# A change to a kernel

A Trainium2 kernel in raw Bass. Each change is traced through the code before it is run; then its result is given, and at the end why.

## The inputs

From the reference program:

~~~python
kernel_name = 'mk_xattn_ffn_d1_seqx_r4_8a6e81'
~~~

The reference program's inputs, by name, type and shape:

~~~text
x: float32 [16, 256, 256]
ctx_768: float32 [16, 77, 192]
L0_xattn_Wq: float32 [256, 512]
L0_xattn_Wk: float32 [192, 512]
L0_xattn_Wv: float32 [192, 512]
L0_xattn_Wo: float32 [512, 256]
L0_xattn_bo: float32 [256]
L0_ffn_wqkv: float32 [2, 256, 1536]
L0_ffn_q_scale: float32 [2, 64]
L0_ffn_k_scale: float32 [2, 64]
L0_ffn_wo: float32 [2, 512, 256]
L0_ffn_ln_g: float32 [2, 256]
L0_ffn_ln_b: float32 [2, 256]
L0_ffn_w1: float32 [2, 256, 1364]
L0_ffn_b1: float32 [2, 1364]
L0_ffn_w2: float32 [2, 682, 256]
L0_ffn_b2: float32 [2, 256]
~~~

## The kernel

This version passes the check below. Parts that the changes do not touch are left out, as marked.

~~~python
from contextlib import ExitStack
import numpy as np
import concourse.bass as bass
from concourse import mybir
F32 = mybir.dt.float32
F32R = mybir.dt.float32r
ALU = mybir.AluOpType
ACT = mybir.ActivationFunctionType
AX = mybir.AxisListType
P = 128
SEQS, T, D = 16, 256, 256
NT = T // P
KC = D // P
HEADS, DH = 8, 64
INNER = HEADS * DH
IC = INNER // P
CTX, CD = 77, 192
LAYERS = 2
ITEMS = LAYERS * SEQS
HID = int(D * 4 * 2 / 3)
FC = -(-HID // P)
# ... lines 22 to 24 left out
QKV = 3 * INNER
# ... lines 26 to 37 left out
WEIGHT = {name: n + 1 for n, name in enumerate(
    ["xq", "xk", "xv", "xo", "wo0", "w20", "q0", "k0", "v0", "w10a", "w10b", "w10c", "q1", "k1", "v1", "wo1", "w11a", "w11b", "w11c", "w21"])}
def rope_tables():
    half = np.arange(0, DH, 2, dtype=np.float32)
    freq = np.arange(T, dtype=np.float32)[:, None] * (1.0 / 10000.0 ** (half / DH))[None, :]
    base = (half + 0.4 * DH) / (1.4 * DH)
# ... lines 44 to 49 left out
    for j, s in enumerate((q, k)):
# ... lines 51 to 57 left out
    return np.eye(P, dtype=np.float32)
# ... lines 59 to 71 left out
def build(nc, x, ctx_in, xwq, xwk, xwv, xwo, xbo, wqkv, qsc, ksc, wo, lng, lnb, w1, b1, w2, b2, rope, mask, ident, out):
    ctx = ExitStack()
    with ctx:
        def sb(name, shape, dt=F32, where=ctx):
            return where.enter_context(nc.sbuf_tensor(name, shape, dt))
        def sem(name):
            return ctx.enter_context(nc.semaphore(name))
        y_dram = nc.dram_tensor("y_state", (SEQS, P, NT, D), F32, kind="Internal").ap()
        x1_dram = nc.dram_tensor("x1_state", (SEQS, P, NT, D), F32, kind="Internal").ap()
        pb = ctx.enter_context(nc.psum_tensor("pb", [P, 8, 512], F32))
        ones_at = sb("ones_at", [P, P])
        id_f = ones_at[:]
        mask_t = sb("mask_t", [P, 2, P])
        half_neg = sb("half_neg", [P, 2 * HEADS])
        eps_t = sb("eps_t", [P, NT])
        cos_t = sb("cos_t", [P, LAYERS, NT, 2, DH])
        sin_t = sb("sin_t", [P, LAYERS, NT, 2, DH])
        b2_t = sb("b2_t", [P, D])
        b1_t = sb("b1_t", [P, LAYERS, 2, FC])
        lng_t = sb("lng_t", [P, LAYERS, KC])
        lnb_t = sb("lnb_t", [P, LAYERS, KC])
        wqkv_hi = sb("wqkv_hi", [P, KC, QKV], F32R)
        wqkv_lo = sb("wqkv_lo", [P, KC, QKV], F32R)
        wo_hi = sb("wo_hi", [P, IC, D], F32R)
        wo_lo = sb("wo_lo", [P, IC, D], F32R)
# ... lines 97 to 100 left out
        raw_a = sb("raw_a", [P, KC * QKV])
        raw_b = sb("raw_b", [P, (IC + FC) * D])
        xk_raw = raw_a[:, 2 * KC * INNER:3 * KC * INNER].rearrange("p (c n) -> p c n", c=2)
        xv_raw = raw_b[:, 0:2 * INNER].rearrange("p (c n) -> p c n", c=2)
# ... lines 105 to 110 left out
        X = ExitStack()
        rope_raw = sb("rope_raw", [P, 2, NT, 2, DH], where=X)
        bo_t = sb("bo_t", [P, D], where=X)
        sc_t = sb("sc_t", [P, LAYERS, 2, 2, DH], where=X)
        xq_hi = sb("xq_hi", [P, KC, INNER], F32R, X)
        xq_lo = sb("xq_lo", [P, KC, INNER], F32R, X)
# ... lines 117 to 120 left out
        xq_t = sb("xq_t", [P, 2, IC, T], where=X)
        xk_t = sb("xk_t", [P, 2, IC, GCTX], where=X)
        x_v = sb("x_v", [P, 2, INNER], where=X)
# ... lines 124 to 128 left out
        xo_hi = sb("xo_hi", [P, IC, D], F32R, X)
        xo_lo = sb("xo_lo", [P, IC, D], F32R, X)
        xo_hi_t = sb("xo_hi_t", [P, IC, T], F32R, X)
        xo_lo_t = sb("xo_lo_t", [P, IC, T], F32R, X)
        x_b = sb("x_b", [P, 2, NT, D], where=X)
        xk_hi = sb("xk_hi", [P, 2, INNER], F32R, X)
        xk_lo = sb("xk_lo", [P, 2, INNER], F32R, X)
        xv_hi = sb("xv_hi", [P, 2, INNER], F32R, X)
        xv_lo = sb("xv_lo", [P, 2, INNER], F32R, X)
# ... lines 138 to 142 left out
        r_cos = sb("r_cos", [P, NT, 2 * INNER], where=L)
        r_sin = sb("r_sin", [P, NT, 2 * INNER], where=L)
# ... lines 145 to 147 left out
        qk_t = sb("qk_t", [P, 2, IC, T], where=L)
        v_t = sb("v_t", [P, 2, NT, INNER], where=L)
# ... lines 150 to 154 left out
        o_hi = sb("o_hi", [P, IC, T], F32R, L)
        o_lo = sb("o_lo", [P, IC, T], F32R, L)
# ... lines 157 to 169 left out
        qk_sq = sb("qk_sq", [P, 2 * INNER], where=L)
# ... lines 171 to 175 left out
        id_in, const_in = sem("id_in"), sem("const_in")
        raw_a_in, raw_b_in = sem("raw_a_in"), sem("raw_b_in")
        xq_in, xk_in, xv_in, bo_in = sem("xq_in"), sem("xk_in"), sem("xv_in"), sem("bo_in")
        w_hi, w_lo = sem("w_hi"), sem("w_lo")
# ... lines 180 to 186 left out
        x_norm = sem("x_norm")
# ... lines 188 to 191 left out
        x_pq, x_pk, x_pv = sem("x_pq"), sem("x_pk"), sem("x_pv")
        x_cq, x_ck, x_cv = sem("x_cq"), sem("x_ck"), sem("x_cv")
# ... lines 194 to 216 left out
        CONSTS = 0
# ... lines 218 to 232 left out
        def l_iterations(eng, run, between):
            for layer in range(LAYERS):
# ... lines 235 to 257 left out
            return LAST_CHUNKS if is_last(n) else list(range(FC))
        def place(n, m):
            return gate_chunks(n).index(m)
        def gates_of(n, m, share):
            order = gate_chunks(n)
            return max([k + 1 for k in range(place(n, m)) if share[order[k]] == share[m]], default=0)
        QKV_PLACE = {(0, 1): 1, (0, 0): 2, (0, 2): 3, (1, 0): 4, (1, 1): 5, (1, 2): 6}
        W1_BANK = [4, 0, 1, 2, 4, 0]
        GL_PLACE = [m % 3 for m in range(FC)]
        S_BANK = [3, 4, 3, 4, 3, 4]
        PT_BANK = [5, 7, 5, 7, 5, 2]
        QT_BANK = [5, 4, 1, 2]
        FIRST_BANK = {(0, 0): 4, (0, 1): 5, (0, 2): 2, (1, 0): 2, (1, 1): 3, (1, 2): 4}
        def is_first(n):
            return isinstance(n, int) and n == 0
        def qkv_bank(a, t, part):
            return FIRST_BANK[t, part] if is_first(a) else part
        def xt_bank(n):
            return 4 if is_first(n) else 3
        def heads_of(u):
            return range(u // 2 * 4 + u % 2, u // 2 * 4 + 4, 2) if u < 4 else range(u % 2, HEADS, 2)
        def layer_of(n, layer):
            return n // SEQS if isinstance(n, int) else layer
        def seq_of(n, layer):
            return n % SEQS if isinstance(n, int) else n[0] * 2 + (n[1] - layer * SEQS)
        def shifted(t):
            whole = t[:]
            return bass.AP(tensor=whole.tensor, offset=whole.offset, ap=[list(whole.ap[0]), [T + 1, KC], [1, T]])
        h_f = h_n[:].rearrange("p t d -> p (t d)").rearrange("p (c t) -> p c t", c=KC)
# ... lines 287 to 293 stand in the diff
            def load_c(group):
                if group:
                    sp.wait_ge(c_rest, group)
                sp.dma_start(c_raw[:], ctx_in[:, :, group * GCTX:(group + 1) * GCTX].rearrange("c p n -> p c n")).then_inc(c_load, 16)
            def load_kv(w, to, done):
                sp.dma_start(to, w.rearrange("(c p) n -> p c n", p=P)).then_inc(done, 16)
            load_x(0)
            sp.dma_start(ones_at[:], ident).then_inc(id_in, 16)
            sp.dma_start(raw_a[:, 0:KC * INNER].rearrange("p (c n) -> p c n", c=KC),
                         xwq.rearrange("(c p) n -> p c n", p=P)).then_inc(xq_in, 16)
            load_kv(xwk, xk_raw, xk_in)
            load_c(0)
            load_kv(xwv, xv_raw, xv_in)
            load_x(1)
# ... lines 308 to 330 stand in the diff
                sp.dma_start(raw_b[:, IC * D:(IC + FC) * D].rearrange("p (c n) -> p c n", c=FC),
                             w2[layer].rearrange("(c p) n -> p c n", p=P)).then_inc(raw_b_in, 16)
            def load_qkv(layer):
                sp.dma_start(raw_a[:].rearrange("p (c n) -> p c n", c=KC),
                             wqkv[layer].rearrange("(c p) n -> p c n", p=P)).then_inc(raw_a_in, 16)
            def load_w1(layer):
                sp.dma_start(raw_a[:, 0:KC * W1C * P].rearrange("p (c n) -> p c n", c=KC),
                             w1[layer].rearrange("(c p) n -> p c n", p=P)).then_inc(raw_a_in, 16)
            def run_x(g):
# ... lines 340 to 347 stand in the diff
                    sp.wait_ge(x_res1, d + 1)
                    sp.dma_start(one(x1_dram, d), x1_x).then_inc(x1_store, 16)
                    sp.wait_ge(y_norm, d + 1)
                    sp.dma_start(one(y_dram, d), y_x).then_inc(y_store, 16)
                if g == SEQS:
                    sp.wait_ge(pe_xt, 1)
                    sp.dma_start(x_cur[:], one(y_dram, 1)).then_inc(cur_load, 16)
                if g < SEQS - 2:
                    sp.wait_ge(x_norm, a + 1)
# ... lines 357 to 364 stand in the diff
                if g == 6:
                    sp.wait_ge(w_lo, WEIGHT["v0"])
                    load_w1(0)
                if g == SEQS - 1:
                    sp.wait_ge(y_store, 16 * (SEQS - 2))
                    sp.wait_ge(x_pv, SEQS)
                    sp.dma_start(x_cur[:], one(y_dram, 0)).then_inc(cur_load, 16)
                    sp.dma_start(x_res[:], one(y_dram, 0)).then_inc(res_load, 16)
                    sp.wait_ge(w_lo, WEIGHT["w10c"])
                    load_qkv(1)
            x_iterations(run_x)
            second, third = slice(TAIL, 2 * TAIL), slice(2 * TAIL + 1, 3 * TAIL + 1)
            rest = slice(TAIL, 2 * TAIL + 1)
            def tail_weights(layer):
                if layer == 0:
                    sp.wait_ge(w_lo, WEIGHT["w20"])
                else:
                    sp.wait_ge(w21_lo, 2)
                sp.dma_start(w2_hi[rest, FC - 1].bitcast(F32), w2_lo[rest, FC - 1].bitcast(F32)).then_inc(tail_w, 16)
            def tail_hi(d):
                sp.wait_ge(dve_hghi, at(d, FC, place(d, FC - 1) + 1))
                sp.dma_start(hg_hi[second, FC - 1].bitcast(F32), hg_hi[0:TAIL, FC - 1].bitcast(F32)).then_inc(tail_load, 16)
            def tail_lo(d):
                sp.wait_ge(pool_hglo, at(d, FC, place(d, FC - 1) + 1))
                sp.dma_start(hg_hi[third, FC - 1].bitcast(F32), hg_lo[0:TAIL, FC - 1].bitcast(F32)).then_inc(tail_load, 16)
            tail_weights(0)
            sp.wait_ge(x1_store, 16 * SEQS)
            sp.wait_ge(y_store, 16 * SEQS)
# ... lines 393 to 396 left out
            def run_l(g, layer=None):
# ... lines 398 to 403 left out
                if c is not None:
# ... lines 405 to 408 left out
                    if isinstance(g, int) and g == SEQS:
                        sp.wait_ge(w_lo, WEIGHT["v1"])
                        load_w1(1)
                    if layer_of(c, layer) == LAYERS - 1:
# ... lines 413 to 417 left out
                if d is not None:
# ... lines 419 to 421 left out
                    dst = out_rows if layer_of(d, layer) == LAYERS - 1 else y_dram
                    sp.dma_start(one(dst, seq_of(d, layer)), x2[:, 1 - par]).then_inc(x2_store[1 - par], 16)
# ... lines 424 to 427 left out
        def _(pe):
            def bank(b):
                return pb[:, b]
            def split_product(dst, pairs):
                for n, (s_hi, s_lo, m_hi, m_lo) in enumerate(pairs):
                    for k, (s, m) in enumerate(((s_hi, m_hi), (s_hi, m_lo), (s_lo, m_hi))):
                        mm = pe.matmul(dst, s, m, start=(n == 0 and k == 0),
# ... lines 435 to 446 left out
            def x_turn(a):
                pe.wait_ge(x_norm, at(a, 1, 1))
                if later(a):
                    pe.wait_ge(x_cq, at(plus(a, -1), 2, 1))
                for c in range(KC):
                    for t in range(NT):
                        mm = pe.transpose(pb[:, 4, c * T + t * P:c * T + t * P + P], xn[:, t, c * P:c * P + P], id_f)
                mm.then_inc(x_tr, 1)
            def x_scores(b, par, t):
                if t == 0:
                    pe.wait_ge(x_cq, at(b, 2, 2))
                    pe.wait_ge(x_ck, IC * (b // GROUP + 1))
# ... lines 459 to 475 left out
            def x_values(b, par, t):
                if t == 0:
                    pe.wait_ge(x_cv, at(b, 1, 1))
# ... lines 479 to 486 left out
            def x_out(a, d):
                if isinstance(d, int) and d == 0:
                    pe.wait_ge(w_lo, WEIGHT["xo"])
                pe.wait_ge(x_ohi, at(d, 2, 2))
                pe.wait_ge(x_olo, at(d, 2, 2))
                for t in range(NT):
                    rows = slice(t * P, t * P + P)
                    mm = split_product(pb[:, 1, t * D:t * D + D],
                                       [(xo_hi_t[:, c, rows], xo_lo_t[:, c, rows], xo_hi[:, c], xo_lo[:, c])
                                        for c in range(IC)])
                mm.then_inc(x_wo, 1)
            def x_queries(a, half):
                if half == 0:
                    pe.wait_ge(x_thi, at(a, 1, 1))
                    pe.wait_ge(x_tlo, at(a, 1, 1))
                for c in (2 * half, 2 * half + 1):
                    cols = slice(c * P, c * P + P)
                    mm = split_product(pb[:, 4 + half, (c % 2) * T:(c % 2) * T + T],
                                       [(xq_hi[:, k, cols], xq_lo[:, k, cols], xn_hi[:, k], xn_lo[:, k])
                                        for k in range(KC)])
                mm.then_inc(x_pq, 1)
            def over_context(dst, pairs):
                for k, (s, m) in enumerate(pairs):
                    mm = pe.matmul(dst, s, m, start=(k == 0), stop=(k == 4))
                return mm
            def x_keys(group, c, b):
                pe.wait_ge(c_rest, group + 1)
                u, cols = group % 2, slice(c * P, c * P + P)
                over_context(pb[:, b, 0:GCTX], [(xk_hi[:, 0, cols], c_hi[:, u, 0]), (xk_hi[:, 0, cols], c_lo[:, u]),
                                                (xk_lo[:, 0, cols], c_hi[:, u, 0]), (xk_hi[:, 1, cols], c_hi[:, u, 1]),
                                                (xk_lo[:, 1, cols], c_hi[:, u, 1])]).then_inc(x_pk, 1)
            def x_values_of(a):
                if a == 0:
                    pe.wait_ge(w_lo, WEIGHT["xv"])
                u, cols = a // GROUP % 2, slice(a % GROUP * CTX, (a % GROUP + 1) * CTX)
                over_context(pb[0:CTX, 7, :], [(c_hi[:, u, 0, cols], xv_hi[:, 0]), (c_hi[:, u, 0, cols], xv_lo[:, 0]),
                                               (c_lo[:, u, cols], xv_hi[:, 0]), (c_hi[:, u, 1, cols], xv_hi[:, 1]),
                                               (c_hi[:, u, 1, cols], xv_lo[:, 1])]).then_inc(x_pv, 1)
            FIRST_KEYS = [2, 3, 1, 6]
            def run_x(g):
                a, b, d, par = x_roles(g)
                was = 1 - par
                if g == 0:
                    idle_products(8, 7)
                    x_turn(0)
                    idle_products(13, 7)
                    pe.wait_ge(w_lo, WEIGHT["xq"])
                    x_queries(0, 0)
                    x_queries(0, 1)
# ... lines 536 to 543 stand in the diff
                if a is not None:
                    x_queries(a, 0)
                if g == SEQS + 1:
                    project(0, None, 1, 2)
# ... lines 548 to 553 stand in the diff
                if b is not None:
                    x_scores(b, was, 1)
                    x_probs(b, 0)
                if g == SEQS:
                    pe.wait_ge(xt_zero, 1)
                    pe.wait_ge(w_lo, WEIGHT["w10c"])
                    project(0, None, 0, 1)
                if a is not None:
                    x_values_of(a)
                    x_queries(a, 1)
                if b is not None:
                    if d is not None:
                        pe.wait_ge(x_res1, at(d, 1, 1))
                    x_probs(b, 1)
                if next_keys(a):
                    x_keys(*next_keys(a), 6)
                if b is not None:
                    if g == SEQS:
                        project(0, None, 0, 0)
                        pe.wait_ge(x_exp, at(b, XUNITS, XUNITS))
                        project(0, None, 0, 2)
                    x_probs(b, 2)
                    x_probs(b, 3)
                    if g == SEQS:
                        project(0, None, 1, 0)
                        project(0, None, 1, 1)
                if a is not None and a < SEQS - 1:
                    x_turn(a + 1)
                if b is not None:
                    if next_keys(a):
                        pe.wait_ge(x_ck, IC + a)
                    if a is not None:
                        pe.wait_ge(x_cv, at(a, 1, 1))
                    for t in range(NT):
                        x_values(b, was, t)
            def project(a, d, t, part):
                b = qkv_bank(a, t, part)
                if t == 0 and isinstance(a, int) and a == SEQS:
                    pe.wait_ge(w_lo, WEIGHT["qkv"[part] + "1"])
# ... lines 593 to 610 left out
                cols = slice(part * INNER, part * INNER + INNER)
# ... lines 612 to 689 left out
            def feed(c, d, k):
# ... lines 691 to 704 left out
                for t in range(NT):
                    rows = slice(t * P, t * P + P)
                    for j, (s, m) in enumerate(products):
# ... lines 708 to 711 left out
            def out_product(c, half):
                pe.wait_ge(dve_olo, at(c, 2, half + 1))
                if half == 0 and isinstance(c, int) and c == SEQS:
                    pe.wait_ge(wo1_lo, 1)
                for t in range(NT):
                    rows = slice(t * P, t * P + P)
                    for k in (2 * half, 2 * half + 1):
                        for j, (s, m) in enumerate(((o_hi, wo_hi), (o_hi, wo_lo), (o_lo, wo_hi))):
                            mm = pe.matmul(pb[:, 6, t * D:t * D + D], s[:, k, rows], m[:, k],
                                           start=(k == 0 and j == 0 and t == 0), stop=(k == IC - 1 and j == 2 and t == NT - 1))
                if half:
# ... lines 723 to 846 left out
        def _(act):
            def split_hi(name, src, dst):
                nc.scalar.activation(dst, src, ACT.Copy).then_inc(w_hi, 1)
            def layer_weights(g):
                if g == 2:
                    act.wait_ge(raw_b_in, 32)
                    split_hi("wo0", raw_b[:, 0:IC * D].rearrange("p (c n) -> p c n", c=IC), wo_hi[:])
                if g == 3:
                    split_hi("w20", raw_b[:, IC * D:].rearrange("p (c n) -> p c n", c=FC), w2_hi[:])
                if 4 <= g < 7:
                    act.wait_ge(raw_a_in, 32)
                    cols = slice((g - 4) * INNER, (g - 3) * INNER)
                    split_hi("qkv"[g - 4] + "0", raw_a[:].rearrange("p (c n) -> p c n", c=KC)[:, :, cols], wqkv_hi[:, :, cols])
                if 8 <= g < 11:
                    act.wait_ge(raw_a_in, 48)
                    chunks = slice((g - 8) * 4, min((g - 7) * 4, W1C))
                    split_hi("w10" + "abc"[g - 8], raw_a[:, 0:KC * W1C * P].rearrange(
                        "p (c m n) -> p c m n", c=KC, n=P)[:, :, chunks], w1_hi[:, :, chunks])
            def c_round(group):
                act.wait_ge(c_load, 16 * (group + 1))
                if group >= 2:
                    act.wait_ge(x_pv, GROUP * (group - 1))
                nc.scalar.activation(c_hi[:, group % 2], c_raw[:], ACT.Copy).then_inc(c_rounded, 1)
            def x_turned(a):
                act.wait_ge(x_tr, at(a, 1, 1))
                nc.scalar.activation(xn_hi[:].rearrange("p c t -> p (c t)"), pb[:, 4], ACT.Copy).then_inc(x_thi, 1)
            def copy_keys(group, c, b):
                act.wait_ge(x_pk, IC * group + c + 1)
                nc.scalar.activation(xk_t[:, group % 2, c], pb[:, b, 0:GCTX], ACT.Copy).then_inc(x_ck, 1)
            def x_exps(b, u):
                act.wait_ge(x_max, at(b, XUNITS, u + 1))
                if later(b):
                    act.wait_ge(x_ptr, at(plus(b, -1), XUNITS, u + 1))
                for k in range(4):
                    e = nc.scalar.activation(x_p[:, u, k, :], pb[:, 2 + u % 2, k * P:k * P + CTX], ACT.Exp,
                                             bias=x_nm[:, u, k:k + 1], scale=1.0, accum_out=x_sum[:, u, k:k + 1])
                e.then_inc(x_exp, 1)
            def x_probs_copy(b, u):
                act.wait_ge(x_ptr, at(b, XUNITS, u + 1))
                nc.scalar.activation(x_pt[0:CTX, u].rearrange("p k n -> p (k n)"), pb[0:CTX, u % 2],
                                     ACT.Copy).then_inc(x_ptc, 1)
            def x_queries_copy(a, par, half):
                act.wait_ge(x_pq, at(a, 2, half + 1))
                nc.scalar.activation(xq_t[:, par, 2 * half:2 * half + 2].rearrange("p c t -> p (c t)"), pb[:, 4 + half],
                                     ACT.Copy, scale=DH ** -0.5).then_inc(x_cq, 1)
            def x_values_copy(a, par):
                act.wait_ge(x_pv, at(a, 1, 1))
                nc.scalar.activation(x_v[0:CTX, par], pb[0:CTX, 7], ACT.Copy).then_inc(x_cv, 1)
# ... lines 895 to 903 stand in the diff
                    act.wait_ge(xv_in, 16)
                    split_hi("xv", xv_raw, xv_hi[:])
                    x_queries_copy(0, 0, 0)
# ... lines 907 to 923 stand in the diff
                if g == SEQS:
                    x_hi(0)
                if b is not None:
                    x_exps(b, 2)
                    x_exps(b, 3)
                if g == SEQS:
                    square(0, 0, 1)
                    square(0, 0, 0)
                if b is not None:
                    x_probs_copy(b, 0)
                    x_probs_copy(b, 1)
                if g == SEQS:
                    copy_v(0, 0, 0)
                if a is not None:
                    x_values_copy(a, par)
                if next_keys(a):
                    copy_keys(*next_keys(a), 6)
                if b is not None:
                    x_probs_copy(b, 2)
                    x_probs_copy(b, 3)
                if a is not None:
                    x_queries_copy(a, par, 1)
                if a is not None and a < SEQS - 1:
                    x_turned(a + 1)
                if g == SEQS:
                    square(0, 1, 0)
                    square(0, 1, 1)
                if g == SEQS + 1:
# ... lines 952 to 957 left out
            def x_hi(n):
                act.wait_ge(pe_xt, at(n, 1, 1))
                dst = shifted(xt_hi)
                nc.scalar.activation(dst, pb[:, xt_bank(n)].rearrange("p (c t) -> p c t", c=KC), ACT.Copy).then_inc(act_xhi, 1)
            def square(a, t, part):
# ... lines 963 to 967 left out
                nc.scalar.activation(qk_sq[:, part * INNER:part * INNER + INNER], pb[:, qkv_bank(a, t, part)], ACT.Square).then_inc(act_sq, 1)
# ... lines 969 to 971 left out
            def scale_h(c, layer):
                act.wait_ge(pe_ht, at(c, 1, 1))
                ly = layer_of(c, layer)
                for k in range(KC):
                    nc.scalar.activation(h_f[:, k], pb[:, 3, k * T:k * T + T], ACT.Identity,
                                         bias=lnb_t[:, ly, k:k + 1], scale=lng_t[:, ly, k:k + 1]).then_inc(act_h, 1)
            def gelu(c, m, layer):
# ... lines 979 to 985 left out
                if m < FC - 1:
                    e = nc.scalar.activation(gl[:, m % 3], pb[:, w, T:2 * T], ACT.Gelu, bias=b1_t[:, ly, 1, m:m + 1])
                else:
                    e = nc.scalar.activation(gl[0:TAIL, m % 3], pb[TAIL_G:TAIL_G + TAIL, w, 0:T], ACT.Gelu,
                                             bias=b1_t[TAIL_G:TAIL_G + TAIL, ly, 1, m:m + 1])
# ... lines 991 to 1016 left out
            def next_weights(g, m):
                if not isinstance(g, int):
                    return
                if g == SEQS - 1 and m < 3:
                    act.wait_ge(raw_a_in, 64)
                    act.wait_ge(pe_qkv, 6 * SEQS)
                    cols = slice(m * INNER, m * INNER + INNER)
                    split_hi("qkv"[m] + "1", raw_a[:].rearrange("p (c n) -> p c n", c=KC)[:, :, cols], wqkv_hi[:, :, cols])
                if g == SEQS + 2 and m == 0:
                    act.wait_ge(pe_w2, SEQS)
                    split_hi("w21", raw_b[:, IC * D:].rearrange("p (c n) -> p c n", c=FC), w2_hi[:])
# ... lines 1028 to 1088 left out
            def between(g):
                if g == SEQS + 1:
                    act.wait_ge(raw_b_in, 64)
                    act.wait_ge(pe_wo, SEQS)
                    split_hi("wo1", raw_b[:, 0:IC * D].rearrange("p (c n) -> p c n", c=IC), wo_hi[:])
                elif g == SEQS + 2:
                    act.wait_ge(raw_a_in, 80)
                    act.wait_ge(pe_w1, FC * SEQS)
                    for k in range(3):
                        chunks = slice(4 * k, min(4 * k + 4, W1C))
                        split_hi("w11" + "abc"[k], raw_a[:, 0:KC * W1C * P].rearrange(
# ... lines 1100 to 1103 left out
        def _(dve):
            def split_lo(name, src, hi, lo):
                dve.wait_ge(w_hi, WEIGHT[name])
                nc.vector.tensor_tensor(lo, src, hi.bitcast(F32), ALU.subtract).then_inc(w_lo, 1)
# ... lines 1108 to 1122 left out
            def x_normed(a, par):
# ... lines 1124 to 1130 left out
                e.then_inc(x_norm, 1)
# ... lines 1132 to 1147 left out
            def layer_weights(g):
                if g == 2:
                    split_lo("wo0", raw_b[:, 0:IC * D].rearrange("p (c n) -> p c n", c=IC), wo_hi[:], wo_lo[:])
                if g == 3:
                    split_lo("w20", raw_b[:, IC * D:].rearrange("p (c n) -> p c n", c=FC), w2_hi[:], w2_lo[:])
                if 4 <= g < 7:
                    cols = slice((g - 4) * INNER, (g - 3) * INNER)
                    split_lo("qkv"[g - 4] + "0", raw_a[:].rearrange("p (c n) -> p c n", c=KC)[:, :, cols],
                             wqkv_hi[:, :, cols], wqkv_lo[:, :, cols])
                if 8 <= g < 11:
                    chunks = slice((g - 8) * 4, min((g - 7) * 4, W1C))
                    split_lo("w10" + "abc"[g - 8], raw_a[:, 0:KC * W1C * P].rearrange(
                        "p (c m n) -> p c m n", c=KC, n=P)[:, :, chunks], w1_hi[:, :, chunks], w1_lo[:, :, chunks])
                if g == 12:
                    dve.wait_ge(const_in, CONSTS)
                    for layer in range(LAYERS):
                        for j, tab in enumerate((cos_t, sin_t)):
                            nc.vector.tensor_tensor(
                                tab[:, layer].rearrange("p t j d -> p t (j d)"),
                                rope_raw[:, j].rearrange("p t j d -> p t (j d)"),
                                sc_t[:, layer, j].rearrange("p j d -> p (j d)").unsqueeze(1).broadcast_to([P, NT, 2 * DH]),
                                ALU.mult).then_inc(const_made, 1)
            def c_rests(group):
                u = group % 2
                dve.wait_ge(c_rounded, group + 1)
                nc.vector.tensor_tensor(c_lo[:, u], c_raw[:, 0], c_hi[:, u, 0].bitcast(F32), ALU.subtract)
                nc.vector.tensor_tensor(c_hi[DH:P, u, 1], c_raw[DH:P, 1], c_hi[DH:P, u, 1].bitcast(F32),
                                        ALU.subtract).then_inc(c_rest, 1)
            def x_residual(d, par):
                dve.wait_ge(x_wo, at(d, 1, 1))
                dve.wait_ge(x_bias, at(d, 1, 1))
                if later(d):
                    dve.wait_ge(x1_store, at(plus(d, -1), 16, 16))
                nc.vector.tensor_tensor(x1_x.rearrange("p t d -> p (t d)"), pb[:, 1],
                                        x_b[:, par].rearrange("p t d -> p (t d)"), ALU.add).then_inc(x_res1, 1)
            def y_stats(d):
                dve.wait_ge(x_res1, at(d, 1, 1))
                for t in range(NT):
                    e = nc.vector.bn_stats(x_st[:, 1, t], x1_x[:, t])
                e.then_inc(y_bst, 1)
            def y_normed(d):
                dve.wait_ge(y_rst, at(d, 1, 1))
                dve.wait_ge(y_bmv, at(d, 1, 1))
                if later(d):
                    dve.wait_ge(y_store, at(plus(d, -1), 16, 16))
                for t in range(NT):
                    e = nc.vector.tensor_scalar(y_x[:, t], x1_x[:, t], x_mv[:, 1, t, 0:1], x_rs[:, 1, t:t + 1],
                                                ALU.subtract, ALU.mult)
                e.then_inc(y_norm, 1)
            def x_out_lo(b, k):
                dve.wait_ge(x_ohi, at(b, 2, k + 1))
                hi = xo_hi_t[:, 2 * k:2 * k + 2].rearrange("p c t -> p (c t)")
                nc.vector.tensor_tensor(xo_lo_t[:, 2 * k:2 * k + 2].rearrange("p c t -> p (c t)"), pb[:, 6 + k],
                                        hi.bitcast(F32), ALU.subtract).then_inc(x_olo, 1)
            def run_x(g):
                a, b, d, par = x_roles(g)
                ahead = a is not None and a < SEQS - 1
                if g == 0:
# ... lines 1206 to 1223 stand in the diff
                    x_maxes(b, 1)
                    x_inverse_sums(b, 0)
                if ahead:
                    x_stats(a + 1, 1 - par)
                if b is not None:
                    x_inverse_sums(b, 1)
                    x_norm_probs(b, 0)
                if g == SEQS + 1:
                    squares(0, 1)
                    clamp(0, 1)
                if d is not None:
                    x_residual(d, par)
                    y_stats(d)
                if g == SEQS:
                    x_lo(0)
                if b is not None:
# ... lines 1240 to 1245 stand in the diff
                    x_inverse_sums(b, 2)
                if d is not None:
                    aggregate(x_mv[:, 1], x_st[:, 1], y_bst, y_bmv, d)
                if b is not None:
                    x_norm_probs(b, 2)
                if ahead:
                    x_normed(a + 1, 1 - par)
# ... lines 1253 to 1258 stand in the diff
                if ahead:
                    x_turned_lo(a + 1)
                if g == SEQS:
                    dve.wait_ge(const_made, 2 * LAYERS)
                    dve.wait_ge(x_bias, SEQS)
                    rotate(0, 0, 0)
                    squares(0, 0)
                    clamp(0, 0)
                if d is not None and d < SEQS - 1:
                    y_normed(d)
                if g == SEQS:
                    rotate(0, 1, 0)
                if b is not None:
                    x_out_lo(b, 0)
                    x_out_lo(b, 1)
            def residual(c):
                dve.wait_ge(pe_wo, at(c, 1, 1))
                dve.wait_ge(res_load, at(c, 16, 16))
                if later(c):
                    dve.wait_ge(pool_x1b, at(plus(c, -1), 1, 1))
                nc.vector.tensor_tensor(x1[:, :, 0:3:2], pb[:, 6].rearrange("p (t c n) -> p t c n", t=NT, c=KC),
                                        x_res[:].rearrange("p t (c n) -> p t c n", c=KC), ALU.add).then_inc(dve_x1, 1)
            def stats_h(c):
                dve.wait_ge(shift_load, at(c, 48, 48))
                for t in range(NT):
                    e = nc.vector.bn_stats(l_st[:, t], x1[:, t, 0:2].rearrange("p c n -> p (c n)"))
                e.then_inc(dve_bst, 1)
                aggregate(l_mv, l_st, dve_bst, dve_bmv, c)
# ... lines 1287 to 1308 left out
            def rotate(a, t, layer):
                dve.wait_ge(act_sq, at(a, 4, 2 * t + 2))
                ly = layer_of(a, layer)
                half = DH // 2
                first = qkv_bank(a, t, 0)
                qk = pb[:, first:first + 2].rearrange("p j (h d) -> p j h d", d=DH)
                for j in range(2):
                    nc.vector.tensor_tensor(r_cos[:, t, j * INNER:j * INNER + INNER].rearrange("p (h d) -> p h d", d=DH),
                                            qk[:, j], cos_t[:, ly, t, j].unsqueeze(1).broadcast_to([P, HEADS, DH]), ALU.mult)
                for s in range(2):
                    o = r_sin[:, t].rearrange("p (j h d) -> p j h d", j=2, d=DH)[:, :, :, s * half:s * half + half]
                    i = qk[:, :, :, half - s * half:DH - s * half]
                    w = sin_t[:, ly, t, :, s * half:s * half + half].unsqueeze(2).broadcast_to([P, 2, HEADS, half])
                    e = nc.vector.tensor_tensor(o, i, w, ALU.mult)
                e.then_inc(dve_rope, 1)
            def maxes(b, j):
                heads = 2 if j < 4 else 4
                keys = 512 // heads
                m = mask_t[:].rearrange("p a n -> p (a n)")[:, 2 * P - keys:]
# ... lines 1328 to 1346 left out
            def gate(c, m, layer):
# ... lines 1348 to 1352 left out
                nc.vector.scalar_tensor_tensor(out=hg[0:rows, m], in0=pb[0:rows, W1_BANK[m], 0:T],
                                               scalar=b1_t[0:rows, ly, 0, m:m + 1], in1=gl[0:rows, m % 3],
# ... lines 1355 to 1371 left out
            def next_qkv(g, part):
                if isinstance(g, int) and g == SEQS - 1:
                    cols = slice(part * INNER, part * INNER + INNER)
                    split_lo("qkv"[part] + "1", raw_a[:].rearrange("p (c n) -> p c n", c=KC)[:, :, cols],
# ... lines 1376 to 1487 left out
                    residual(b)
            def between(g):
                if g == 2:
                    dve.wait_ge(zero_made, 1)
            x_iterations(run_x)
            l_iterations(dve, run_l, between)
        @block.gpsimd
        def _(pool):
            nc.gpsimd.memset(half_neg[:], -0.5).then_inc(norm_made, 1)
            nc.gpsimd.memset(eps_t[:], EPS).then_inc(norm_made, 1)
            pool.wait_ge(norm_made, 2)
            def deviation(var, eps_out, out, n, s_in, s_in_v, s_eps, s_out):
                pool.wait_ge(s_in, s_in_v)
                nc.gpsimd.tensor_tensor(eps_out, var, eps_t[:], ALU.add).then_inc(s_eps, 1)
                pool.wait_ge(s_eps, at(n, 1, 1))
                nc.gpsimd.tensor_tensor(out, eps_out, half_neg[:, 0:NT], ALU.pow).then_inc(s_out, 1)
            def x_bias_rows(a, par):
                pool.wait_ge(x_load[par], of_parity(a))
                nc.gpsimd.tensor_tensor(x_b[:, par], x_in[:, par], bo_t[:].unsqueeze(1).broadcast_to([P, NT, D]),
                                        ALU.add).then_inc(x_bias, 1)
            def run_x(g):
                a, b, d, par = x_roles(g)
                if g == 0:
                    deviation(x_mv[:, 0, :, 1], x_ve[:, 0], x_rs[:, 0], 0, x_bmv, 1, x_eps, x_rst)
                if d is not None and d < SEQS - 2:
                    pool.wait_ge(x_res1, d + 1)
                    x_bias_rows(d + 2, par)
                if a is not None and a < SEQS - 1:
# ... lines 1516 to 1521 stand in the diff
                    pool.wait_ge(x_pv, SEQS)
                    nc.gpsimd.memset(xt_hi[:, T:T + 1].bitcast(F32), 0.0)
                    nc.gpsimd.memset(xt_lo[:, T:T + 1].bitcast(F32), 0.0).then_inc(xt_zero, 1)
                if g == SEQS + 1:
                    rotated(0, 1)
                if d is not None:
                    deviation(x_mv[:, 1, :, 1], x_ve[:, 1], x_rs[:, 1], d, y_bmv, d + 1, y_eps, y_rst)
                if g == SEQS:
                    rotated(0, 0)
            def inverse_norms(a, t):
                pool.wait_ge(dve_cl, at(a, NT, t + 1))
                nc.gpsimd.tensor_tensor(n_inv[:, t], n_cl[:, t], half_neg[:], ALU.pow).then_inc(pool_inv, 1)
            def add_parts(a, t):
                pool.wait_ge(dve_rope, at(a, NT, t + 1))
                nc.gpsimd.tensor_tensor(r_cos[:, t], r_cos[:, t], r_sin[:, t], ALU.add).then_inc(pool_sum, 1)
            def norm_qk(a, t):
                pool.wait_ge(pool_inv, at(a, NT, t + 1))
                pool.wait_ge(pool_sum, at(a, NT, t + 1))
                rows = r_cos[:, t].rearrange("p (h d) -> p h d", d=DH)
                nc.gpsimd.tensor_tensor(rows, rows, n_inv[:, t].unsqueeze(2).broadcast_to([P, 2 * HEADS, DH]),
                                        ALU.mult).then_inc(pool_qk, 1)
            def rotated(a, t):
                add_parts(a, t)
                inverse_norms(a, t)
                norm_qk(a, t)
            def kept_rows(c, d, layer):
                pool.wait_ge(dve_x1, at(c, 1, 1))
                if d is not None:
                    pool.wait_ge(dve_x2, at(d, 1, 1))
                if layer_of(c, layer) == LAYERS - 1:
                    pool.wait_ge(orig_load, at(plus(c, -SEQS), 16, 16))
                    more = x_orig[:].rearrange("p t (c n) -> p t c n", c=KC)
                else:
                    more = b2_t[:].rearrange("p (c n) -> p c n", c=KC).unsqueeze(1).broadcast_to([P, NT, KC, P])
# ... lines 1556 to 1562 left out
            def next_wo():
                pool.wait_ge(w_hi, WEIGHT["wo1"])
                nc.gpsimd.tensor_tensor(wo_lo[:], raw_b[:, 0:IC * D].rearrange("p (c n) -> p c n", c=IC), wo_hi[:].bitcast(F32),
                                        ALU.subtract).then_inc(wo1_lo, 1)
            def next_w1(k):
                chunks = slice(4 * k, min(4 * k + 4, W1C))
                pool.wait_ge(w_hi, WEIGHT["w11" + "abc"[k]])
                nc.gpsimd.tensor_tensor(w1_lo[:, :, chunks], raw_a[:, 0:KC * W1C * P].rearrange(
                    "p (c m n) -> p c m n", c=KC, n=P)[:, :, chunks], w1_hi[:, :, chunks].bitcast(F32),
                    ALU.subtract).then_inc(w11_lo, 1)
            def next_w2(half):
                chunks = slice(3 * half, 3 * half + 3)
                pool.wait_ge(w_hi, WEIGHT["w21"])
                nc.gpsimd.tensor_tensor(w2_lo[:, chunks], raw_b[:, IC * D:].rearrange("p (c n) -> p c n", c=FC)[:, chunks],
# ... lines 1577 to 1609 left out
def kernel(x, ctx_768, L0_xattn_Wq, L0_xattn_Wk, L0_xattn_Wv, L0_xattn_Wo, L0_xattn_bo, L0_ffn_wqkv, L0_ffn_q_scale,
# ... lines 1611 to 1619 left out
    b1 = np.asarray(L0_ffn_b1)
    w1_p = np.zeros((LAYERS, D, W1C, P), w1.dtype)
    b1_p = np.zeros((LAYERS, P, 2, FC), b1.dtype)
    for m in range(FC):
        n = P if m < FC - 1 else TAIL
        for part in range(2):
            src = slice(part * HID + m * P, part * HID + m * P + n)
            chunk, to = (2 * m + part, 0) if m < FC - 1 else (W1C - 1, part * TAIL_G)
            w1_p[:, :, chunk, to:to + n] = w1[:, :, src]
            b1_p[:, to:to + n, part, m] = b1[:, src]
# ... lines 1630 to 1633 left out
    for row in (HID + TAIL, HID + 2 * TAIL + 1):
        w2[LAYERS - 1, row] = np.asarray(L0_ffn_b2)[LAYERS - 1]
    by_channel = lambda v: np.ascontiguousarray(np.asarray(v).reshape(LAYERS, KC, P).transpose(0, 2, 1))
# ... lines 1637 to 1640 left out
    arrays = {
# ... lines 1642 to 1644 left out
        "wqkv": np.asarray(L0_ffn_wqkv), "qsc": np.asarray(L0_ffn_q_scale), "ksc": np.asarray(L0_ffn_k_scale),
        "wo": np.asarray(L0_ffn_wo), "lng": by_channel(L0_ffn_ln_g), "lnb": by_channel(L0_ffn_ln_b),
        "w1": w1_p.reshape(LAYERS, D, W1C * P), "b1": b1_p,
        "w2": w2, "b2": np.asarray(L0_ffn_b2)[0],
        "rope": rope_tables(), "mask": masks(), "ident": identity(),
# ... lines 1650 to 1652 left out
    for name, a in arrays.items():
        arrays[name] = a = np.ascontiguousarray(a)
        args.append(nc.dram_tensor(name, a.shape, mybir.dt.from_np(a.dtype), kind="ExternalInput").ap())
    args.append(nc.dram_tensor("out", (SEQS, T, D), F32, kind="ExternalOutput").ap())
# ... lines 1657 to 1659 left out
~~~

## The check

Each version is built for the chip and then run in the instruction-level simulator with its race detector on. The run must end, and the outputs must be finite and agree with the reference within bounds. A version can fail by a data race, a semaphore race, a deadlock, NaN or inf, wrong values, a read of memory that it has not written, or a refusal by the build. The simulator fills memory that was never written with NaN and refuses most reads of bytes that still belong to an earlier tile.

## Change 1, to the kernel above

~~~diff
--- before.py
+++ after.py
@@ -287,7 +287,6 @@
         block = ctx.enter_context(nc.Block())
         @block.sync
         def _(sp):
-            nonlocal CONSTS
             def load_x(n):
                 par = (n if isinstance(n, int) else n[1]) % 2
                 sp.dma_start(x_in[:, par], one(x_rows, index(n))).then_inc(x_load[par], 16)
@@ -308,23 +307,25 @@
             sp.dma_start(bo_t[:], xbo.partition_broadcast(P)).then_inc(bo_in, 16)
             sp.dma_start(raw_a[:, KC * INNER:KC * INNER + IC * D].rearrange("p (c n) -> p c n", c=IC),
                          xwo.rearrange("(c p) n -> p c n", p=P)).then_inc(raw_a_in, 16)
-            consts = [
-                (mask_t[:], mask),
-                (rope_raw[:], rope),
-                (b2_t[:], b2.partition_broadcast(P)),
-            ]
-            for layer in range(LAYERS):
-                consts.append((b1_t[:, layer], b1[layer]))
-                consts.append((lng_t[:, layer], lng[layer]))
-                consts.append((lnb_t[:, layer], lnb[layer]))
-                for j, s in enumerate((qsc, ksc)):
-                    consts.append((sc_t[:, layer, 0, j], s[layer].partition_broadcast(P)))
-                    for half in range(2):
-                        consts.append((sc_t[:, layer, 1, j, half * 32:half * 32 + 32],
-                                       s[layer, 32 - half * 32:64 - half * 32].partition_broadcast(P)))
-            for dst, src in consts:
-                sp.dma_start(dst, src).then_inc(const_in, 16)
-            CONSTS = 16 * len(consts)
+            def load_consts():
+                nonlocal CONSTS
+                consts = [
+                    (mask_t[:], mask),
+                    (rope_raw[:], rope),
+                    (b2_t[:], b2.partition_broadcast(P)),
+                ]
+                for layer in range(LAYERS):
+                    consts.append((b1_t[:, layer], b1[layer]))
+                    consts.append((lng_t[:, layer], lng[layer]))
+                    consts.append((lnb_t[:, layer], lnb[layer]))
+                    for j, s in enumerate((qsc, ksc)):
+                        consts.append((sc_t[:, layer, 0, j], s[layer].partition_broadcast(P)))
+                        for half in range(2):
+                            consts.append((sc_t[:, layer, 1, j, half * 32:half * 32 + 32],
+                                           s[layer, 32 - half * 32:64 - half * 32].partition_broadcast(P)))
+                for dst, src in consts:
+                    sp.dma_start(dst, src).then_inc(const_in, 16)
+                CONSTS = 16 * len(consts)
             def load_b(layer):
                 sp.dma_start(raw_b[:, 0:IC * D].rearrange("p (c n) -> p c n", c=IC),
                              wo[layer].rearrange("(c p) n -> p c n", p=P)).then_inc(raw_b_in, 16)
@@ -340,8 +341,6 @@
                 a, b, d, par = x_roles(g)
                 if g == 0:
                     load_c(1)
-                    sp.wait_ge(w_lo, WEIGHT["xv"])
-                    load_b(0)
                 if g in (GROUP, 2 * GROUP):
                     load_c(g // GROUP + 1)
                 if d is not None:
@@ -357,8 +356,12 @@
                     sp.wait_ge(x_bias, a + 1)
                     load_x(a + 2)
                 if g == 0:
+                    sp.wait_ge(w_lo, WEIGHT["xv"])
+                    load_b(0)
+                if g == 1:
                     sp.wait_ge(w_lo, WEIGHT["xo"])
                     load_qkv(0)
+                    load_consts()
                 if g == 4:
                     sp.wait_ge(w_lo, WEIGHT["w20"])
                     load_b(1)
@@ -536,8 +539,8 @@
                     pe.wait_ge(w_lo, WEIGHT["xk"])
                     for c in range(IC):
                         x_keys(0, c, FIRST_KEYS[c])
+                    x_turn(1)
                     x_values_of(0)
-                    x_turn(1)
                     return
                 if b is not None:
                     x_scores(b, was, 0)
@@ -548,6 +551,7 @@
                 if d is not None:
                     x_out(a, d)
                 if g == 1:
+                    pe.wait_ge(x_cv, 1)
                     idle_products(12, 7)
                 if g == SEQS:
                     turn_x(0)
@@ -895,9 +899,9 @@
             def run_x(g):
                 a, b, d, par = x_roles(g)
                 if g == 0:
-                    x_turned(0)
                     act.wait_ge(xq_in, 16)
                     split_hi("xq", raw_a[:, 0:KC * INNER].rearrange("p (c n) -> p c n", c=KC), xq_hi[:])
+                    x_turned(0)
                     act.wait_ge(xk_in, 16)
                     split_hi("xk", xk_raw, xk_hi[:])
                     c_round(0)
@@ -907,17 +911,18 @@
                     x_queries_copy(0, 0, 1)
                     for c in range(IC):
                         copy_keys(0, c, (2, 3, 1, 6)[c])
+                    x_turned(1)
                     x_values_copy(0, 0)
-                    x_turned(1)
-                    act.wait_ge(raw_a_in, 16)
-                    split_hi("xo", raw_a[:, KC * INNER:KC * INNER + IC * D].rearrange("p (c n) -> p c n", c=IC), xo_hi[:])
-                    c_round(1)
                     return
                 if b is not None:
                     x_exps(b, 0)
                     x_exps(b, 1)
                 if a is not None:
                     x_queries_copy(a, par, 0)
+                if g == 1:
+                    c_round(1)
+                    act.wait_ge(raw_a_in, 16)
+                    split_hi("xo", raw_a[:, KC * INNER:KC * INNER + IC * D].rearrange("p (c n) -> p c n", c=IC), xo_hi[:])
                 layer_weights(g)
                 if g in (GROUP, 2 * GROUP):
                     c_round(g // GROUP + 1)
@@ -1206,18 +1211,15 @@
                     x_stats(0, 0)
                     aggregate(x_mv[:, 0], x_st[:, 0], x_bst, x_bmv, 0)
                     x_normed(0, 0)
+                    split_lo("xq", raw_a[:, 0:KC * INNER].rearrange("p (c n) -> p c n", c=KC), xq_hi[:], xq_lo[:])
                     x_turned_lo(0)
-                    split_lo("xq", raw_a[:, 0:KC * INNER].rearrange("p (c n) -> p c n", c=KC), xq_hi[:], xq_lo[:])
                     split_lo("xk", xk_raw, xk_hi[:], xk_lo[:])
                     c_rests(0)
-                    split_lo("xv", xv_raw, xv_hi[:], xv_lo[:])
                     x_stats(1, 1)
                     aggregate(x_mv[:, 0], x_st[:, 0], x_bst, x_bmv, 1)
+                    split_lo("xv", xv_raw, xv_hi[:], xv_lo[:])
                     x_normed(1, 1)
                     x_turned_lo(1)
-                    split_lo("xo", raw_a[:, KC * INNER:KC * INNER + IC * D].rearrange("p (c n) -> p c n", c=IC), xo_hi[:],
-                             xo_lo[:])
-                    c_rests(1)
                     return
                 if b is not None:
                     x_maxes(b, 0)
@@ -1240,6 +1242,8 @@
                     x_maxes(b, 2)
                     x_norm_probs(b, 1)
                     x_maxes(b, 3)
+                if g == 1:
+                    c_rests(1)
                 if ahead:
                     aggregate(x_mv[:, 0], x_st[:, 0], x_bst, x_bmv, a + 1)
                 if b is not None:
@@ -1253,6 +1257,9 @@
                 if b is not None:
                     x_inverse_sums(b, 3)
                     x_norm_probs(b, 3)
+                if g == 1:
+                    split_lo("xo", raw_a[:, KC * INNER:KC * INNER + IC * D].rearrange("p (c n) -> p c n", c=IC), xo_hi[:],
+                             xo_lo[:])
                 layer_weights(g)
                 if g in (GROUP, 2 * GROUP):
                     c_rests(g // GROUP + 1)
@@ -1516,6 +1523,7 @@
                     deviation(x_mv[:, 0, :, 1], x_ve[:, 0], x_rs[:, 0], a + 1, x_bmv, a + 2, x_eps, x_rst)
                 if g == 0:
                     pool.wait_ge(bo_in, 16)
+                    pool.wait_ge(x_norm, 2)
                     x_bias_rows(0, 0)
                     x_bias_rows(1, 1)
                 if g == SEQS:
~~~

### Trace

1. Hunks in order.
- SP: `nonlocal CONSTS` moves into a new `load_consts()`; the 21 const DMAs (`const_in`) leave the prologue.
- SP g=0: the wait `w_lo >= WEIGHT["xv"]` and `load_b(0)` (`raw_b`) move behind `load_x(2)`. The `xo` wait, `load_qkv(0)` (`raw_a`) and `load_consts()` move to g=1.
- PE g=0: `x_turn(1)` (bank 4) now precedes `x_values_of(0)` (bank 7). PE g=1: `x_cv >= 1` is added before `idle_products(12, 7)`.
- ACT g=0: split `xq` now precedes `x_turned(0)`, and `x_turned(1)` precedes `x_values_copy(0, 0)`. `c_round(1)` and split `xo` move to g=1.
- DVE g=0: split `xq` precedes `x_turned_lo(0)`, and split `xv` follows `aggregate(..., 1)`. `c_rests(1)` and split `xo` move to g=1, in two places.
- Pool g=0: `x_norm >= 2` is added before the two bias rows.

2. `CONSTS`. `load_consts` binds the `CONSTS = 0` of `build`; the enclosing `_(sp)` no longer assigns it. Count: 3 + 2*(3 + 2*3) = 21, so 336. The SP body comes first in the code, and `x_iterations(run_x)` reaches g=1 inside it, before the DVE body evaluates `dve.wait_ge(const_in, CONSTS)` at g=12. That wait therefore takes 336. `rope_raw` and `sc_t` are read only behind it. No other `const_in` wait is printed. The printed readers of `mask_t`, `b1_t` and `b2_t` belong to the later layer phase. Closed for what is visible.

3. Weight counters. `WEIGHT` is xq 1, xk 2, xv 3, xo 4, wo0 5. ACT emits xq, xk, xv at g=0, xo at g=1 and wo0 at g=2; `layer_weights(1)` emits nothing. DVE emits the same sequence. Every `w_hi` and `w_lo` threshold still names its own weight.

4. Staging memory. `raw_a` holds xq in 0:1024, xo in 1024:2048 and xk in 2048:3072. `load_qkv(0)` overwrites all of it after `w_lo >= 4`, which follows all three lo splits, each behind its hi split. `load_b(0)` overwrites xv in `raw_b[:, 0:1024]` after `w_lo >= 3`. ACT reads xo after `raw_a_in >= 16`, and the second increment group cannot start before `w_lo = 4`. Safe.

5. Does the start deadlock? DVE: x_normed(0) needs pool `deviation(0)`, issued first there. Split `xq` needs `w_hi` 1, which ACT now gives before `x_turned(0)`; that needs only `xq_in`. `x_turned_lo(0)` then follows `x_thi` 1, and PE needs `w_lo` 1 and `x_tlo` 1 for the queries. All are supplied without any need of the queries. `c_rests(0)` needs `c_rounded` 1; ACT reaches it after `xk_in` and `c_load` 16. Split `xv` needs `w_hi` 3, which ACT emits right after `c_round(0)` and `xv_in`. `x_normed(1, 1)` needs pool `deviation(1)`, which stands before Pool's new wait.

6. Pool's new wait: `x_norm >= 2` comes from `x_normed(1, 1)`. Does that depend on SP work behind `x_bias`? SP loaded x 0, x 1, c 0, xv and bo in the prologue. `load_x(2)` waits for `x_bias >= 1`, and nothing in DVE g=0 needs x 2. DVE `x_stats(2)` at g=1 then gets it. No cycle.

7. PE `x_turn(1)`: it waits for `x_norm` 2 and `x_cq` 1. ACT gives `x_cq` 1 and 2 and copies the keys before `x_turned(1)`. Bank 4 is free: `x_cq` 1 follows the copy of query half 0. `xn_hi` is overwritten by `x_turned(1)` after ACT waited for `x_pq` 2, so both query halves finished reading it. `xn_lo` is rewritten by `x_turned_lo(1)`; its body is left out, but it must read `xn_hi` of the second turn, behind `x_thi` 2 in its paired role.

8. Bank 7. Formerly `x_values_copy(0, 0)` preceded `x_turned(1)` on ACT, so PE's `x_thi` 2 covered the bank read. Now it does not. Does the idle product race the copy? `pe.wait_ge(x_cv, 1)` stands before `idle_products(12, 7)`, and also before `x_values_of(1)`. `x_values_copy` needs `x_pv` 1, issued by PE at g=0 with `w_lo` 3. ACT meets it before any g=1 work. The order is restored with no cycle.

9. `c_round(1)` and `c_rests(1)` at g=1. SP `load_c(1)` waits for `c_rest >= 1`, so `c_raw` is no longer read. ACT runs `x_exps(0, 0..1)`, then the query copy (`x_pq` 3), then `c_round(1)` with `c_load >= 32`. PE `x_queries(1, 0)` needs `x_thi` and `x_tlo` 2, both from g=0, and needs no c 1.
The `IC + a` threshold implies that `next_keys(1)` gives the first chunk of group 1, so PE waits for `c_rest >= 2` after `x_probs(0, 1)`. DVE reaches `c_rests(1)` after `x_maxes(0, 3)` and `x_norm_probs(0, 1)`. The scores for maxes 2 and 3 come from `x_scores(b, was, 1)`, issued before the keys. `x_exps(0, 2)` and `(0, 3)` follow `c_round(1)` on ACT but are needed by DVE only from `x_inverse_sums(b, 2)` on, after `c_rests(1)`. No cycle appears in the printed order. The interior waits of scores and probs are left out.

10. Split `xo` at g=1: ACT issues it after `c_round(1)`; DVE takes it late in g=1, after `x_norm_probs(0, 3)`. ACT's exps 2 and 3 do not depend on it. SP blocks at g=1 on `w_lo` 4, having already issued `load_x(3)` (`x_norm` 2, `x_bias` 2). DVE g=1 needs x 2 only; x 4 is needed at g=3. PE `x_out(1st)` at g=2 waits for `w_lo` 4. ACT `wo0` at g=2 waits for `raw_b_in` 32, and both transfers of `load_b(0)` were issued at g=0.

11. Shared statistics on DVE: `x_st` and `x_mv` of item 1 are written after `x_normed(0, 0)`. `x_turned_lo(0)` still lies between them, through `x_tr` and the completed `x_norm` 1. Pool `deviation(1)` follows `x_bmv` 2. At g=1 the inserted `c_rests(1)` touches only c buffers, between `x_stats(2)` and its aggregate. `c_hi[DH:P, 1, 1]` is read and rewritten by one instruction after `c_rounded` 2, and PE reads it after `c_rest` 2. New neighbours share no bytes.

12. Weighing: the riskiest new access is bank 7 under the idle products and the delayed value copy, closed by `pe.wait_ge(x_cv, 1)`. The next is the cross-engine order around `c_rest >= 2`, which runs through. Space, shapes and operands do not change. The forecast is a pass, with the residual risk in unprinted helper bodies.

Verdict before the run: it passes the check (chance of passing: 88 in 100).

### Result

The version passed the check. It also gave the right result on a Trainium2 chip.

## Why change 1 passed

A near version failed with a data race:

~~~text
PsumBankConflict: PSUM bank conflict (core 0): PE WRITE(pb) and the earlier Activation READ(pb) both use PSUM bank 7, partitions 0-31, and nothing orders them: the earlier instruction is Activation instruction #13 and engine PE is only synchronized with Activation instructions through #12.
Prior Instruction I-9143 : ACT Activation wait:S[x_pv]>=1 out=[dt.float32@x_v_set:[[1024, 77], [1, 512]]] in=[dt.float32@pb_set+3584:[[4096, 77], [1, 512]], 0, 1, 0] func=ActivationFunctionType.Copy  update:S[x_cv]++1
[cut]
~~~

From that version to this one:

~~~diff
--- before.py
+++ after.py
@@ -552,4 +552,5 @@
                     x_out(a, d)
                 if g == 1:
+                    pe.wait_ge(x_cv, 1)
                     idle_products(12, 7)
                 if g == SEQS:
~~~

ACT now issues `x_turned(1)` before `x_values_copy(0, 0)`, and that copy reads `pb[0:CTX, 7]`. PE reaches `idle_products(12, 7)` at g=1 after `x_queries(1, 0)`, whose `x_thi` wait is met by `x_turned(1)`. That wait no longer covers the copy.

Counting ACT instructions at g=0: xq split, turn 0, xk split, `c_round(0)`, xv split, two query copies and four key copies make 11. `x_turned(1)` is #12 and the value copy is #13. The near version lacks only `pe.wait_ge(x_cv, 1)`, and the message says exactly this: PE is synchronized "through #12", and the earlier read of bank 7 is "#13", with update `S[x_cv]++1`. In the older order the copy came before `x_turned(1)`, so the same `x_thi` wait covered it.

The rule comes from the message and from the Trainium skill's PSUM page: two engines on one bank and quadrant need an ordering, whatever the addresses. The added wait is met by the copy's own completion increment. It adds no cycle: the copy needs `x_pv` 1, which PE increments at g=0.

The trace in hindsight. The forecast was right. Step 8 decided it: it saw that `x_thi` 2 no longer covers the bank 7 read and named `pe.wait_ge(x_cv, 1)` as the closing line; the near version's message confirms this. Step 7 rested on the left-out body of `x_turned_lo`, step 9 on the unprinted waits of scores and probs, and step 2 was closed only for what is visible. The pass and the chip result settle these doubts for this version: the start does not deadlock, and the moved constants arrive in time.

To carry over. When two instructions on one engine swap places, list the waits on other engines that the later one used to satisfy for the earlier. Check that each reuse of the earlier one's PSUM bank still waits for its completion.
